# A change to a kernel

A Trainium2 kernel in raw Bass for eight cores. Each change is traced through the code before it is run; then its result is given, and at the end why.

## The inputs

The reference program's inputs, by name, type and shape, before any split over the cores:

~~~text
L0_attn_hidden_states: float32 [8, 2048, 1024]
L0_attn_Wq: float32 [256, 1024]
L0_attn_Wk: float32 [256, 1024]
L0_attn_Wv: float32 [1024, 1024]
L0_attn_Wo: float32 [1024, 1024]
L0_attn_g_weight: float32 [64]
L0_ffn_W1: float32 [4096, 1024]
L0_ffn_b1: float32 [4096]
L0_ffn_W2: float32 [1024, 4096]
L0_ffn_b2: float32 [1024]
~~~

## The kernel

This version passes the check below. Parts that the changes do not touch are left out, as marked.

~~~python
import contextlib
import math
import numpy as np
import concourse.bass as bass
import concourse.mybir as mybir
from concourse.bass_utils import run_bass_kernel_spmd
F32 = mybir.dt.float32
BF16 = mybir.dt.bfloat16
AF = mybir.ActivationFunctionType
ALU = mybir.AluOpType
AX = mybir.AxisListType.X
T = 2048
D = 1024
E = 64
FF = 4096
NT = 16
KD = 8
NI = 32
NJ = 32
SC = 1.0 / math.sqrt(32.0)
BI = 4.0 / math.sqrt(32.0)
KB = 1024
SBUF_BASE = 16512
EMPTIED_BY = {"q": "D", "k": "D", "qk": "D", "qg": "A", "qv": "AD", "s": "A",
              "vk": "AD", "v": "A", "kx": "A", "q2": "A", "vv": "A", "v1": "A", "t": "A",
              "wo": "D", "th": "D"}
TH_SLOT = 26
def ln_tile(i):
    return {0: 5, 1: 6, 2: 8, 3: 9}.get(i, i + 7 if i <= 8 else None)
LN_LATE = {0: 4, 2: 7, 4: 10}
def turned_first(i):
    t = ln_tile(i - 1) if i else None
    return () if t is None else (t,)
def turned_late(i):
    return (LN_LATE[i],) if i in LN_LATE else ()
def own_unit(n):
    if 16 <= n < 28:
        return ("kx", n)
    return ("v", n) if n % 16 == 15 else ("vk", n)
def side_unit(i):
    B, ph = i // 4, i % 4
    if i < 16:
        base = 16 + 4 * (B - 1)
        if B == 0:
            return (None, None, ("qk", 1), ("qg", 1))[ph]
        return (("vv", base), ("qk", B + 1), ("qv", B + 1), ("v1", base + 3))[ph]
    elif B < 7 and ph in (1, 2):
        return (("qk", "qg")[ph - 1], B + 1)
    return None
def side_value(B):
    return 16 + 4 * (B - 2) + 2
def value_unit(n):
    if not 16 <= n < 28:
        return own_unit(n)
    m, r = divmod(n - 16, 4)
    return (("vv", n), ("vv", n - 1), ("qv", m + 2), ("v1", n))[r]
def square_unit(B):
    return ("qv" if 2 <= B <= 4 else "qg", B)
N_FIRST = 17
N_SETUP = 26
# ... lines 61 to 79 left out
UNITS = unit_table()
UID = {u: n for n, u in enumerate(UNITS)}
A_DONE = []
D_DONE = []
# ... lines 84 to 86 left out
PAIR_NO = [(n - UID[("s", 31)]) % 2 for n in range(len(UNITS))]
# ... lines 88 to 91 left out
LAST_ON_PAIR = [max([m for m in range(n) if PAIR_NO[m] == PAIR_NO[n]], default=None)
                for n in range(len(UNITS))]
LOADS = [("a1", n) for n in range(16)] + [("t1", n) for n in range(12)]
# ... lines 95 to 97 left out
LID = {x: n for n, x in enumerate(LOADS)}
STG = [n % 2 for n in range(28)] + [None] * (len(LOADS) - 28)
# ... lines 100 to 103 left out
ORD = [STG[:n + 1].count(STG[n]) for n in range(len(LOADS))]
GP_Q = {3: 1, 6: 2, 10: 3, 14: 4, 18: 5, 22: 6, 26: 7}
GP_LOADS = {8: [0, 1], 25: [16], 26: [17], 30: [18]}
# ... lines 107 to 110 left out
T_PE = 4
# ... lines 112 to 114 left out
def updates(i):
    return i + 1 if i < 15 else i
NU = 16
NG = 2 * NU
PRODUCTS = ("P1", "P7", "P5", "P6", "P2", "P4", "P3")
def up_order():
    order = []
    for g in range(NG):
        for name in PRODUCTS:
            if name not in ("P7", "P4"):
                order.append((g, name))
            elif g >= 2:
                order.append((g - 1, name))
        if g == 0:
            order += [(0, "P7"), (0, "P4")]
    return order + [(NG - 1, "P7"), (NG - 1, "P4")]
UP_NO = {x: n + 1 for n, x in enumerate(up_order())}
DOWN_NO = {}
for _q in (0, 1):
    for _b in ("C11", "C12", "C21", "C22"):
        DOWN_NO[(_q, _b)] = len(DOWN_NO) + 1
for _q in range(2, 8):
    for _b in ("P1", "P5", "P6", "P2", "P7", "P3", "P4"):
        DOWN_NO[(_q, _b)] = len(DOWN_NO) + 1
OUT = []
for _q in range(8):
    _a, _b = 8 * (_q // 4) + _q % 4, 8 * (_q // 4) + 4 + _q % 4
    if _q < 2:
        OUT += [("C11", _a, 0), ("C12", _a, 1), ("C21", _b, 0), ("C22", _b, 1)]
    else:
        OUT += [("C11", _a, 0), ("C22", _b, 1), ("C12", _a, 1), ("C21", _b, 0)]
def out_no(q, name):
    return 4 * q + [x[0] for x in OUT[4 * q:4 * q + 4]].index(name)
LAST_OF = {"C11": "P2", "C22": "P7", "C12": "P3", "C21": "P4"}
ROW_SUM_AT = {21: "T1", 23: "T2", 25: "T4", 27: "T3"}
SIGN_AT = {20: 0, 22: 1, 24: 2, 26: 3, 28: 4, 30: 5}
def build_program():
    nc = bass.Bass("TRN2", target_bir_lowering=False)
    x_d = nc.dram_tensor("x", [T, D], F32, kind="ExternalInput").ap()
    wqk_d = nc.dram_tensor("wqk", [2, 128, KD, 256], F32, kind="ExternalInput").ap()
    wv_d = nc.dram_tensor("wv", [2, KD, 128, 512], F32, kind="ExternalInput").ap()
    wo_d = nc.dram_tensor("wo", [KD, 2, 128, 512], F32, kind="ExternalInput").ap()
    g_d = nc.dram_tensor("g128", [128, 1], F32, kind="ExternalInput").ap()
    w1_d = nc.dram_tensor("w1r", [16, 4, 128, 512], F32, kind="ExternalInput").ap()
    b1_d = nc.dram_tensor("b1r", [128, 32], F32, kind="ExternalInput").ap()
    w2_d = nc.dram_tensor("w2r", [16, 4, 128, 512], F32, kind="ExternalInput").ap()
    b2_d = nc.dram_tensor("b2r", [1, D], F32, kind="ExternalInput").ap()
    out_d = nc.dram_tensor("out", [T, D], F32, kind="ExternalOutput").ap()
    res_scr = nc.dram_tensor("res_scr", [T, D], F32, kind="Internal").ap()
    h_scr = nc.dram_tensor("h_scr", [NJ, 128, 4, 256], BF16, kind="Internal").ap()
    def at(name, shape, dt, off_kb):
        return nc.alloc_sbuf_tensor_at(name, shape, dt,
                                       offset=SBUF_BASE + int(off_kb * KB))
# ... lines 168 to 173 left out
    tx = {("T1", 0): at("tx10", [128, 4, 4, 128], BF16, 60),
          ("T2", 0): at("tx20", [128, 4, 4, 128], BF16, 76),
          ("T4", 0): at("tx40", [128, 4, 4, 128], BF16, 200),
          ("T1", 1): at("tx11", [128, 4, 4, 128], BF16, 84),
          ("T2", 1): at("tx21", [128, 4, 4, 128], BF16, 88),
          ("T4", 1): at("tx41", [128, 4, 4, 128], BF16, 48)}
    hP = [at("hP0", [128, 4, 16, 2, 128], BF16, 148),
          at("hP1", [128, 4, 16, 2, 128], BF16, 116)]
    hst = at("hst", [128, 2, 1024], BF16, 80)
    s5 = at("s5", [128, 2, 512], F32, 180)
    u2 = at("u2", [128, 2, 512], F32, 184)
# ... lines 185 to 195 left out
    res = at("res", [128, 4, 512], F32, 36)
# ... lines 197 to 223 left out
    KX = at("KX", [128, 8, 64], BF16, 196.5)
# ... lines 225 to 231 left out
    C_G, C_EPS, C_BI, C_Z, C_O, C_J = 0, 1, 2, 3, 4, 12
# ... lines 233 to 235 left out
    C_ST = 80
    C_MV = 104
    C_SD = 108
    C_RC = 110
    C_SS = 112
    C_SR = 128
    C_RI = 144
    C_ONES = 256
    def cc(col, n=1):
        return consts[:, col:col + n]
    nc.const_aps.register(F32, 0.0, cc(C_Z))
    nc.const_aps.register(F32, 1.0, cc(C_O))
    pSS = nc.alloc_psum_tensor("pSS", [128, 1024], F32)
    pST = nc.alloc_psum_tensor("pST", [128, 1024], F32)
    pY = nc.alloc_psum_tensor("pY", [128, 1024], F32)
    pW = nc.alloc_psum_tensor("pW", [128, 1024], F32)
    def set_of(g):
        return (pSS, pST) if g == 0 or g % 2 else (pW, pY)
    def set_before(g):
        return {0: None, 1: 0, 2: None}.get(g, g - 2)
    def up_bank(g, name):
        v, w = set_of(g)
        return {"C11": v[:, 0:512], "C12": v[:, 512:1024],
                "C21": w[:, 0:512], "C22": w[:, 512:1024]}[name]
    def down_bank(q, name):
        v, w = (pSS, pST) if q % 2 else (pW, pY)
        return {"C11": v[:, 0:512], "C12": v[:, 512:1024],
                "C21": w[:, 0:512], "C22": w[:, 512:1024]}[name]
    def h_part(q, u, par, half):
        return hP[u // 8][:, q % 4, 2 * (u % 8) + par, half, :]
    def h_parts(q, jh, par, half):
        return hP[jh][:, q % 4, par:16:2, half, :]
    def bank(key, half=0):
        t = (pSS, pW, pY)[PAIR_NO[UID[key]]]
        return t[:, 512 * half:512 * half + 512]
    def banks(key):
        return (pSS, pW, pY)[PAIR_NO[UID[key]]][:]
    ctx = contextlib.ExitStack()
    def S(name):
        return ctx.enter_context(nc.semaphore(name))
    class Ring:
        def __init__(self, name, k):
            self.s = [S(f"{name}{n}") for n in range(k)]
        def inc(self, dma, i):
            dma.then_inc(self.s[i % len(self.s)], 16)
        def wait_done(self, e, i):
            e.wait_ge(self.s[i % len(self.s)], 16 * (i // len(self.s) + 1))
    dC = S("dC"); dB2 = S("dB2"); dX = Ring("dX", 4); dA2 = Ring("dA2", 3)
    dQK = [S("dQK0"), S("dQK1")]; dV0 = [S("dV0a"), S("dV0b")]; dV1 = [S("dV1a"), S("dV1b")]; dWO = S("dWO")
    dQS = S("dQS"); dQP = S("dQP"); dQR = S("dQR"); dYT = Ring("dYT", 2); dXS = Ring("dXS", 2)
    dRS = Ring("dRS", 3); dRL = Ring("dRL", 4); dO = Ring("dO", 4)
    dL = [S(f"dL{n}") for n in range(6)]
    sIO = S("sIO"); gMK = S("gMK"); sMS = S("sMS"); sSU = S("sSU")
    sLB = S("sLB"); sLA = S("sLA"); sLS = S("sLS"); sLR = S("sLR"); sXN = S("sXN")
    pWU = S("pWU"); pYD = S("pYD"); pU = S("pU")
    pTH = S("pTH"); pT = S("pT"); pP = S("pP"); pD = S("pD")
    aT = S("aT"); aW = S("aW"); aYS = S("aYS"); aRS = S("aRS"); aS0 = S("aS0")
    sA1 = S("sA1"); sA1D = S("sA1D"); sA2 = [S("sA2a"), S("sA2d")]; sSG = S("sSG"); sRW = S("sRW"); aG = S("aG")
    aSD = S("aSD"); aS5 = S("aS5"); aU2 = S("aU2")
    aDS = S("aDS"); aD5 = S("aD5"); aDU = S("aDU")
    dQM = S("dQM"); dW = S("dW"); dKF = S("dKF"); dRD = S("dRD"); dRC = S("dRC")
    dNM = S("dNM"); dS1 = S("dS1"); sTR = S("sTR"); sTH = S("sTH"); sTC = S("sTC")
    sWOG = S("sWOG"); sT1 = S("sT1"); sT2 = S("sT2"); sTA = S("sTA")
    dRB = S("dRB"); dRX = S("dRX"); dOE = S("dOE"); dRU = S("dRU")
    dC12 = S("dC12"); dC22 = S("dC22"); sTS = S("sTS")
    sWA = S("sWA"); sWS = S("sWS"); sTW = S("sTW"); sTWA = S("sTWA"); sHA = S("sHA")
    sH = {"S1": S("sH1"), "S2": S("sH2"), "S3": S("sH3"), "S4": S("sH4")}
    dHS = [S("dHS0"), S("dHS1")]; dHL = Ring("dHL", 2)
    def load_done(e, key):
        n = LID[key]
        e.wait_ge(dL[STG[n]], 16 * ORD[n])
    def unit_filled(e, key):
        e.wait_ge(pWU, UID[key] + 1)
    def unit_emptied(e, key):
        if "A" in EMPTIED_BY[key[0]]:
            e.wait_ge(aW, A_DONE[UID[key]])
        if "D" in EMPTIED_BY[key[0]]:
            e.wait_ge(dW, D_DONE[UID[key]])
    def bank_free(e, key):
        m = LAST_ON_PAIR[UID[key]]
        if m is not None:
            unit_emptied(e, UNITS[m])
    def q_ready(e, B):
        unit_emptied(e, ("qk" if B else "q", B))
    def k_ready(e, B):
        unit_emptied(e, ("qk" if B else "k", B))
    TURN = (pW, pSS, pST, pY)
    def product(e, g, name):
        e.wait_ge(pP, UP_NO[(g, name)])
    def down_product(e, q, name):
        e.wait_ge(pD, DOWN_NO[(q, name)])
    def evicted(e, q, name):
        e.wait_ge(dOE, out_no(q, name) + 1)
    def turned(e, t):
        if t < T_PE:
            e.wait_ge(aT, t + 1)
        else:
            unit_emptied(e, ("t", t))
    Q_SHARE = 4
    def values(n):
        return v2[:, n - 16, :] if 16 <= n < 28 else vk[:, n % 2, 0:512]
    def q_block(e, B, heads, done):
        q_ready(e, B)
        for h in heads:
            e.dma_start(out=qblk[16 * h:16 * h + 16, B % 2, h, :],
                        in_=qkT[16 * h:16 * h + 16, B % 2, 0, :]).then_inc(done, 16)
    def sync_stream(e):
        def x_in(t):
            dX.inc(e.dma_start(out=xr[:, t % 4, :],
                               in_=x_d[t * 128:(t + 1) * 128, :]), t)
        def x_next(t):
            e.wait_ge(sXN, t + 1)
            if t == 0:
                e.wait_ge(dQK[0], 16)
            elif t <= 2:
                e.wait_ge(dV0[t - 1], 16)
            if t + 4 < NT:
                x_in(t + 4)
# ... lines 354 to 357 left out
        def q_raw(B):
            q_ready(e, B)
            for g in range(2):
                e.dma_start(out=qf1[64:128, B % 2, g, :],
                            in_=qkT[64 * g:64 * g + 64, B % 2, 0, :]).then_inc(dQR, 16)
        def y_out(i):
            e.wait_ge(dNM, i + 1)
            if i >= 2:
                dYT.wait_done(e, i - 2)
            dYT.inc(e.dma_start(
                out=yT[:, i % 16, 4 * (i // 16):4 * (i // 16) + 4, :],
                in_=ytm[:, i % 2, :].rearrange("p (b i) -> p b i", b=4, i=128),
                transpose=True), i)
        def res_out(c):
            unit_emptied(e, ("wo", 16 + c))
            dRS.inc(e.dma_start(out=res_scr[c * 128:(c + 1) * 128, :],
                                in_=rst[:, c % 3, :]), c)
        for t in range(3):
# ... lines 376 to 393 left out
        for c in (13, 14, 15):
            res_out(c)
        def a2_in(n):
            if n >= 3:
                e.wait_ge(sA2[(n - 3) % 2], (n - 3) // 2 + 1)
            else:
                unit_filled(e, ("wo", 31))
            dA2.inc(e.dma_start(
                out=stg2[n % 3][:].rearrange("p (m f) -> p m f", m=4, f=512),
                in_=w2_d[n].rearrange("m p f -> p m f")), n)
        def spill(u):
            for par in range(2):
                e.wait_ge(aG, 2 * (2 * u + 1) + 1 + par)
                e.dma_start(out=h_scr[2 * u + par].rearrange("p k x -> p (k x)"),
                            in_=hst[:, par, :]).then_inc(dHS[par], 16)
        for n in range(3):
            a2_in(n)
        for f in range(2, NG + 1):
            if 3 <= f < 16:
                a2_in(f)
            if f % 2 == 0:
                spill((f - 2) // 2)
        def res_in(n):
            name, t, dh = OUT[n]
            if n >= 4:
                dO.wait_done(e, n - 4)
            dRL.inc(e.dma_start(out=res[:, n % 4, :],
                                in_=res_scr[t * 128:(t + 1) * 128,
                                            dh * 512:(dh + 1) * 512]), n)
            if n >= 2:
                e.wait_ge(dRX, n - 1)
            dXS.inc(e.dma_start(out=xs[:, n % 2, :],
                                in_=x_d[t * 128:(t + 1) * 128,
                                        dh * 512:(dh + 1) * 512]), n)
        def final_out(n):
            name, t, dh = OUT[n]
            e.wait_ge(dOE, n + 1)
            dO.inc(e.dma_start(out=out_d[t * 128:(t + 1) * 128,
                                         dh * 512:(dh + 1) * 512],
                               in_=res[:, n % 4, :]), n)
        def h_in(q):
            for jh in range(2):
                dHL.inc(e.dma_start(
                    out=hP[jh][:, q % 4, :, :, :].rearrange("p j h t -> p j (h t)"),
                    in_=h_scr[16 * jh:16 * jh + 16, :, q % 4, :].rearrange(
                        "j p x -> p j x")), 2 * (q - 4) + jh)
        e.wait_ge(sT2, 16)
        for c in (13, 14, 15):
            dRS.wait_done(e, c)
        for par in range(2):
            e.wait_ge(dHS[par], 16 * NU)
        for n in range(3):
            res_in(n)
        for n in range(32):
            if n in (0, 4, 12, 16):
                q = {0: 0, 4: 1, 12: 2, 16: 3}[n]
                down_product(e, q, "C22" if q < 2 else "P4")
                h_in(q + 4)
            final_out(n)
            if n + 3 < 32:
                res_in(n + 3)
        for n in range(28, 32):
            dO.wait_done(e, n)
    def gp_stream(e):
        e.iota(tio[:].rearrange("p a b -> p (a b)"), [[1, 128]], base=0,
               channel_multiplier=-1,
               allow_small_or_imprecise_dtypes=True).then_inc(sIO, 1)
# ... lines 461 to 480 left out
        def wo_in(n):
            e.dma_start(
                out=wo[:, 2 * n:2 * n + 2, :].rearrange("p k (h f) -> p (k h) f",
                                                        h=2, f=512),
                in_=wo_d[2 * n:2 * n + 2].rearrange("k h p f -> p (k h) f")
            ).then_inc(dWO, 16)
        def load(n):
            kind, u = LOADS[n]
            before = [m for m in range(n) if STG[m] == STG[n]]
            if before:
                was, wu = LOADS[before[-1]]
                if was == "a1" and wu in A1_DVE:
                    e.wait_ge(sA1D, A1_DVE.index(wu) + 1)
                elif was == "a1":
                    e.wait_ge(sA1, A1_ACT.index(wu) + 1)
                else:
                    e.wait_ge({"t1": sT1, "t2": sT2}[was], wu + 1)
            if kind == "t2" and u < 2:
                e.wait_ge(sA2[1], 7 + u)
            if kind == "t2" and u in (8, 9):
                product(e, NG - 1, "P4")
            src = w1_d[u] if kind in ("a1", "t1") else w2_d[u]
            e.dma_start(out=stg[STG[n]][:].rearrange("p (m f) -> p m f", m=4, f=512),
                        in_=src.rearrange("m p f -> p m f")).then_inc(dL[STG[n]], 16)
# ... lines 505 to 519 left out
            if i == 10:
                e.dma_start(out=b2bc[:], in_=b2_d.broadcast_to([128, D])).then_inc(dB2, 16)
            for n in GP_LOADS.get(i, []):
                load(n)
        for n in range(19, len(LOADS)):
            load(n)
    def vec_stream(e):
        su = [0]
        def pub(ins):
            su[0] += 1
            ins.then_inc(sSU, 1)
        def fence():
            e.wait_ge(sSU, su[0])
        def ln_a(t):
            dX.wait_done(e, t)
            s6 = C_ST + 12 * (t % 2)
            e.bn_stats(cc(s6, 6), xr[:, t % 4, 0:512]).then_inc(sLB, 1)
            e.bn_stats(cc(s6 + 6, 6), xr[:, t % 4, 512:1024]).then_inc(sLB, 1)
            e.wait_ge(sLB, 2 * t + 2)
            e.bn_aggr(cc(C_MV + 2 * (t % 2), 2), cc(s6, 12)).then_inc(sLA, 1)
        def ln_b(t):
            e.wait_ge(sLS, t + 1)
            e.reciprocal(cc(C_RC + t % 2), cc(C_SD + t % 2)).then_inc(sLR, 1)
            if t >= T_PE + 2:
                unit_filled(e, ("t", t - 2))
            elif t >= 2:
                e.wait_ge(pT, t - 1)
            e.wait_ge(sLR, t + 1)
            e.tensor_scalar(xn_tm[:, t % 2, :], xr[:, t % 4, :],
                            cc(C_MV + 2 * (t % 2)), cc(C_RC + t % 2),
                            ALU.subtract, ALU.mult).then_inc(sXN, 1)
# ... lines 551 to 610 left out
        def empty_first(kind, half):
            unit_filled(e, (kind, 0))
            e.tensor_copy(qkT[:, 0, half, :], bank((kind, 0))).then_inc(dW, 1)
        def empty_qk(B):
            unit_filled(e, ("qk", B))
            e.tensor_copy(qkT[:, B % 2, :, :].rearrange("p a t -> p (a t)"),
                          banks(("qk", B))).then_inc(dW, 1)
        def empty_kx(n):
            key = own_unit(n)
            if key[0] == "vk":
                unit_filled(e, key)
                e.tensor_copy(vk[:, n % 2, 512:1024], bank(key, 1)).then_inc(dW, 1)
        def empty_v(B):
            unit_filled(e, ("qv", B))
            e.tensor_copy(values(side_value(B)), bank(("qv", B), 1)).then_inc(dW, 1)
# ... lines 626 to 657 left out
        def rms_and_scale(i):
            b = i % 2
            e.wait_ge(aRS, i + 1)
            ri = cc(C_RI + 8 * b, 8)
            e.reciprocal(ri, cc(C_SR + 8 * b, 8)).then_inc(dRC, 1)
            if i >= 2:
                dYT.wait_done(e, i - 2)
            e.wait_ge(dRC, i + 1)
            e.tensor_tensor(
                ytm[:, b, :].rearrange("p (h f) -> p h f", h=8, f=E),
                pY[:, 512 * b:512 * b + 512].rearrange("p (h f) -> p h f", h=8, f=E),
                ri.unsqueeze(2).broadcast_to([128, 8, E]), ALU.mult).then_inc(dNM, 1)
        def square_sums(i):
            b = i % 2
            e.wait_ge(aYS, i + 1)
            e.tensor_reduce(cc(C_SS + 8 * b, 8),
                            ysq[:].rearrange("p (h f) -> p h f", h=8, f=E),
                            AX, ALU.add).then_inc(dRD, 1)
        def empty_wo(i):
            c = i - 16
            unit_filled(e, ("wo", i))
            if c >= 3:
                dRS.wait_done(e, c - 3)
            if c == 0:
                e.wait_ge(dB2, 16)
            e.tensor_tensor(rst[:, c % 3, :], banks(("wo", i)), b2bc[:],
                            ALU.add).then_inc(dW, 1)
        def abs_sum(key, col):
            load_done(e, key)
            e.tensor_reduce(cc(col), stg[STG[LID[key]]][:], AX, ALU.add,
                            apply_absolute_value=True).then_inc(sA1D, 1)
        def sum_part(i):
            if i in A1_SLOT and A1_SLOT.index(i) in A1_DVE:
                n = A1_SLOT.index(i)
                abs_sum(("a1", n), C_A1 + n)
        def abs_sum2(n):
            dA2.wait_done(e, n)
            e.tensor_reduce(cc(C_A2 + n), stg2[n % 3][:], AX, ALU.add,
                            apply_absolute_value=True).then_inc(sA2[1], 1)
        def threshold(src, n, col):
            e.tensor_scalar(cc(C_TH), src, 1.0 / (FF * D), 1e-8, ALU.mult,
                            ALU.max).then_inc(sTH, 1)
            e.wait_ge(sTH, n + 1)
            e.tensor_scalar(cc(col), cc(C_TH), 0.5, None, ALU.mult).then_inc(sTC, 1)
            e.tensor_scalar(cc(col + 1), cc(C_TH), -0.5, None,
                            ALU.mult).then_inc(sTC, 1)
            e.wait_ge(sTC, 2 * n + 2)
        tern = [0]
        def ternary(dst, key, col, done, part=slice(0, 2048)):
            load_done(e, key)
            src = stg[STG[LID[key]]][:, part]
            dst = dst[:, part]
            e.tensor_single_scalar(dst, src, cc(col + 1), ALU.is_lt).then_inc(sTA, 1)
            tern[0] += 1
            e.wait_ge(sTA, tern[0])
            last = e.scalar_tensor_tensor(dst, src, cc(col), dst, ALU.is_gt,
                                          ALU.subtract)
            if part.stop == 2048:
                last.then_inc(done, 1)
        def ternary1(u, part=slice(0, 2048)):
            if u == 1:
                unit_filled(e, own_unit(31))
            if u == 2:
                for c in (13, 14, 15):
                    dRS.wait_done(e, c)
            if u >= 3:
                product(e, 2 * (u - 3) + 1, "P4")
            ternary(w1c[u % 3][:, 0:4, :].rearrange("p m f -> p (m f)"),
                    ("t1", u), C_T1, sT1, part)
        def sums1(u):
            w = w1c[u % 3]
            e.wait_ge(sT1, u + 1)
            e.tensor_tensor(w[:, 4, :], w[:, 2, :], w[:, 3, :], ALU.add).then_inc(sWA, 1)
            e.wait_ge(sWA, 2 * u + 1)
            e.tensor_tensor(w[:, 5, :], w[:, 4, :], w[:, 0, :],
                            ALU.subtract).then_inc(sWA, 1)
            e.tensor_tensor(w[:, 2, :], w[:, 0, :], w[:, 2, :], ALU.subtract)
            e.wait_ge(sWA, 2 * u + 2)
            e.tensor_tensor(w[:, 6, :], w[:, 1, :], w[:, 5, :],
                            ALU.subtract).then_inc(sWS, 1)
        def ternary2(u):
            load_done(e, ("t2", u))
            e.wait_ge(sSG, u + 1)
            dst = wr[u][:].rearrange("p j f -> p (j f)")
            e.scalar_tensor_tensor(dst, stg[STG[LID[("t2", u)]]][:], cc(C_T2), dst,
                                   ALU.is_gt, ALU.min).then_inc(sT2, 1)
# ... lines 744 to 762 left out
        def add12(g):
            product(e, g, "P3")
            e.wait_ge(aU2, g + 1)
            b = up_bank(g, "C12")
            e.tensor_tensor(b, b, u2[:, g % 2, :], ALU.add).then_inc(dC12, 1)
        def add22(g):
            product(e, g, "P7")
            e.wait_ge(aS5, g + 1)
            m = set_before(g)
            if m is not None:
                e.wait_ge(aG, 2 * m + 2)
            e.tensor_tensor(up_bank(g, "C22"), up_bank(g, "C21"), s5[:, g % 2, :],
                            ALU.add).then_inc(dC22, 1)
# ... lines 776 to 783 left out
        for i in range(NI):
            B = i // 4
# ... lines 786 to 855 left out
        for g in range(2, NG):
# ... lines 857 to 872 left out
            if g == 19:
                e.wait_ge(pTH, 1)
                threshold(up_bank(19, "C22")[:, 0:1], 1, C_T2)
            if g in SIGN_AT:
                ternary2(SIGN_AT[g])
        add22(NG - 1)
        add12(NG - 1)
        def sums2(u, name):
            t1, t2, t4 = (tw[k][:, u, :] for k in ("T1", "T2", "T4"))
            w = wr[u]
            if name == "T1":
                e.wait_ge(sT2, u + 1)
                e.tensor_tensor(t1, w[:, 1, :], w[:, 0, :], ALU.subtract).then_inc(sTWA, 1)
            elif name == "T2":
                e.wait_ge(sTWA, u + 1)
                e.tensor_tensor(t2, w[:, 3, :], t1, ALU.subtract).then_inc(sTW, 1)
            elif name == "T3":
                e.tensor_tensor(w[:, 1, :], w[:, 3, :], w[:, 1, :],
                                ALU.subtract).then_inc(sTW, 1)
            else:
                e.tensor_tensor(t4, w[:, 2, :], t2, ALU.subtract).then_inc(sTW, 1)
        hs = [0]
        def own_sum(ins):
            hs[0] += 1
            ins.then_inc(sHA, 1)
        def sums_h(q, name):
            if q >= 4:
                for jh in range(2):
                    dHL.wait_done(e, 2 * (q - 4) + jh)
            if q > 2:
                down_product(e, q - 1, {"S1": "P5", "S2": "P6", "S4": "P3",
                                        "S3": "P6"}[name])
            e.wait_ge(sHA, hs[0])
            for jh in range(2):
                a11, a12 = (h_parts(q, jh, par, 0) for par in range(2))
                a21, a22 = (h_parts(q, jh, par, 1) for par in range(2))
                s1, s2, s4 = (hS[k][:, 8 * jh:8 * jh + 8, :] for k in ("S1", "S2", "S4"))
                if name == "S1":
                    ins = e.tensor_tensor(s1, a21, a22, ALU.add)
                elif name == "S2":
                    ins = e.tensor_tensor(s2, s1, a11, ALU.subtract)
                elif name == "S3":
                    ins = e.tensor_tensor(a21, a11, a21, ALU.subtract)
                else:
                    ins = e.tensor_tensor(s4, a12, s2, ALU.subtract)
                own_sum(ins)
            e.wait_ge(sHA, hs[0])
            e.sem_inc(sH[name], 1)
        done = 0
        for u in range(len(SIGN_AT), NU):
            ternary2(u)
            while done * 10 < 16 * (u - 5):
                sums2(done, "T1")
                sums2(done, "T2")
                done += 1
        for name in ("S1", "S2", "S3", "S4"):
            sums_h(2, name)
        def out_part(n):
            q = n // 4
            name, t, dh = OUT[n]
            r = res[:, n % 4, :]
            dRL.wait_done(e, n)
            dXS.wait_done(e, n)
            e.tensor_tensor(r, r, xs[:, n % 2, :], ALU.add).then_inc(dRX, 1)
            e.wait_ge(dRX, n + 1)
            if q >= 2 and name == "C22":
                e.wait_ge(aD5, q - 1)
                e.tensor_tensor(r, r, ds5[:], ALU.add).then_inc(dRU, 1)
                e.wait_ge(dRU, 2 * (q - 2) + 1)
            if q >= 2 and name == "C12":
                e.wait_ge(aDU, q - 1)
                e.tensor_tensor(r, r, du2[:], ALU.add).then_inc(dRU, 1)
                e.wait_ge(dRU, 2 * (q - 2) + 2)
            down_product(e, q, name if q < 2 else LAST_OF[name])
            src = "C21" if q >= 2 and name == "C22" else name
            e.tensor_tensor(r, down_bank(q, src), r, ALU.add).then_inc(dOE, 1)
        for n in range(8):
            out_part(n)
        for u in range(NU):
            sums2(u, "T3")
        for u in range(NU):
            sums2(u, "T4")
        for q in range(2, 8):
            more = q + 1 < 8
            if more:
                sums_h(q + 1, "S1")
                sums_h(q + 1, "S2")
                sums_h(q + 1, "S3")
            out_part(4 * q)
            out_part(4 * q + 1)
            out_part(4 * q + 2)
            if more:
                sums_h(q + 1, "S4")
            out_part(4 * q + 3)
    def sca_stream(e):
        e.wait_ge(sSU, 4)
        e.activation(cc(C_J), cc(C_Z), AF.Sqrt)
        def ln_sqrt(t):
            e.wait_ge(sLA, t + 1)
            e.activation(cc(C_SD + t % 2), cc(C_MV + 2 * (t % 2) + 1), AF.Sqrt,
                         bias=cc(C_EPS)).then_inc(sLS, 1)
        def empty_own(n):
            key = own_unit(n)
            unit_filled(e, key)
            if key[0] in ("vk", "v"):
                ins = e.copy(vk[:, n % 2, 0:512], bank(key))
            else:
                ins = e.copy(vk[:, n % 2, 512:1024], bank(key))
            ins.then_inc(aW, 1)
        def empty_turned(t):
            unit_filled(e, ("t", t))
            e.copy(xnT[:, t, :, :].rearrange("p k f -> p (k f)"),
                   banks(("t", t))).then_inc(aW, 1)
        def features_q(n):
            unit_filled(e, ("q2", n))
            e.activation(qf0[:, n % 2, :, :].rearrange("p h f -> p (h f)"),
                         banks(("q2", n)), AF.Square).then_inc(aW, 1)
# ... lines 990 to 1002 left out
        def rms_sqrt(i):
            e.wait_ge(dRD, i + 1)
            e.activation(cc(C_SR + 8 * (i % 2), 8), cc(C_SS + 8 * (i % 2), 8), AF.Sqrt,
                         scale=1.0 / E, bias=cc(C_EPS)).then_inc(aRS, 1)
        def abs_sum(key, col, done):
            load_done(e, key)
            buf = stg[STG[LID[key]]][:]
            e.activation(buf, buf, AF.Abs, accum_out=cc(col)).then_inc(done, 1)
        def sum_part(i):
            if i in A1_SLOT and A1_SLOT.index(i) in A1_ACT:
                n = A1_SLOT.index(i)
                abs_sum(("a1", n), C_A1 + n, sA1)
        def turn_out(t):
            e.wait_ge(pT, t + 1)
            e.copy(xnT[:, t, :, :].rearrange("p k f -> p (k f)"),
                   TURN[t][:]).then_inc(aT, 1)
# ... lines 1019 to 1061 left out
        def seed(g):
            product(e, g, "P1")
            if g == 2:
                unit_emptied(e, ("wo", 30))
            elif g:
                e.wait_ge(aG, 2 * set_before(g) + 2)
            e.copy(up_bank(g, "C21"), up_bank(g, "C11")).then_inc(aSD, 1)
        def keep5(g):
            product(e, g, "P5")
            if g >= 2:
                e.wait_ge(dC22, g - 1)
            e.copy(s5[:, g % 2, :], up_bank(g, "C12")).then_inc(aS5, 1)
        def keep_u2(g):
            product(e, g, "P6")
            if g >= 2:
                e.wait_ge(dC12, g - 1)
            e.copy(u2[:, g % 2, :], up_bank(g, "C21")).then_inc(aU2, 1)
        def gelu(g, par):
            u, p = g // 2, g % 2
            j = 2 * u + par
            if par:
                product(e, g, "P4")
                e.wait_ge(dC22, g + 1)
            else:
                e.wait_ge(dC12, g + 1)
            if p and u:
                e.wait_ge(dHS[par], 16 * u)
            if p:
                dst = hst[:, par, :].rearrange("p (k h t) -> p h k t", k=4, h=2, t=128)
            else:
                dst = hP[j // 16][:, :, j % 16, :, :].rearrange("p k h t -> p h k t")
            e.activation(dst, set_of(g)[par][:].rearrange("p (h k t) -> p h k t",
                                                          h=2, k=4, t=128),
                         AF.Gelu, bias=cc(C_B1 + j)).then_inc(aG, 1)
        def abs_sum2(n):
            dA2.wait_done(e, n)
            buf = stg2[n % 3][:]
            e.activation(buf, buf, AF.Abs, accum_out=cc(C_A2 + n)).then_inc(sA2[0], 1)
        def sign2(u):
            load_done(e, ("t2", u))
            if u == 0:
                e.wait_ge(sTC, 4)
                e.wait_ge(sA2[0], 8)
                e.wait_ge(sA2[1], 8)
            if u == 3:
                for c in (13, 14, 15):
                    dRS.wait_done(e, c)
            if u in (4, 5):
                e.wait_ge(sT2, 4)
            elif u in (6, 7):
                e.wait_ge(sT2, 3)
            elif u >= 8:
                product(e, NG - 1, "P4")
            if u == 15:
                for par in range(2):
                    e.wait_ge(dHS[par], 16 * NU)
            e.activation(wr[u][:].rearrange("p j f -> p (j f)"),
                         stg[STG[LID[("t2", u)]]][:], AF.Sign,
                         bias=cc(C_T2)).then_inc(sSG, 1)
        seed(0)
        keep5(0)
        rms_sqrt(31)
        e.wait_ge(dC, 32)
        keep_u2(0)
        gelu(0, 0)
        gelu(0, 1)
        seed(1)
        keep5(1)
        keep_u2(1)
        for g in range(2, NG):
            seed(g)
            if g % 2 and 3 <= g <= 17:
                abs_sum2(g - 3)
            if g in SIGN_AT:
                sign2(SIGN_AT[g])
            keep5(g)
            gelu(g - 1, 0)
            keep_u2(g)
            gelu(g - 1, 1)
        gelu(NG - 1, 0)
        gelu(NG - 1, 1)
        for u in range(len(SIGN_AT), NU):
            sign2(u)
        for q in range(2, 8):
            down_product(e, q, "P1")
            evicted(e, q - 2, "C21")
            e.copy(down_bank(q, "C21"), down_bank(q, "C11")).then_inc(aDS, 1)
            down_product(e, q, "P5")
            if q > 2:
                evicted(e, q - 1, "C22")
            else:
                e.wait_ge(dC22, NG)
            e.copy(ds5[:], down_bank(q, "C12")).then_inc(aD5, 1)
            down_product(e, q, "P6")
            if q > 2:
                evicted(e, q - 1, "C12")
            else:
                e.wait_ge(dC22, NG)
            e.copy(du2[:], down_bank(q, "C21")).then_inc(aDU, 1)
    def ten_stream(e):
        def proj_q_or_k(dst, B, o):
            hf, t0 = B // 4, 4 * (B % 4)
            for kd in range(KD):
                mm = e.matmul(dst, wqk[:, hf, kd, o:o + 128],
                              xnT[:, t0:t0 + 4, kd, :],
                              start=(kd == 0), stop=(kd == KD - 1))
            return mm
        def proj_v(dst, n):
            hf, c = n // 16, n % 16
            for sem in (dV0, dV1)[hf]:
                e.wait_ge(sem, 16)
            turned(e, c)
            for kd in range(KD):
                mm = e.matmul(dst, xnT[:, c, kd, :], wv[:, hf, kd, :],
                              start=(kd == 0), stop=(kd == KD - 1))
            return mm
# ... lines 1178 to 1190 left out
        def spread_q(n):
            key = ("q2", n)
            B, c4 = n // 4, n % 4
            bank_free(e, key)
            q_ready(e, B)
            for h in range(8):
                mm = e.matmul(banks(key)[:, 128 * h:128 * h + 128],
                              L0[:, h, :, :].rearrange("p o i -> p (o i)"),
                              qkT[:, B % 2, 0, 128 * c4:128 * c4 + 128],
                              start=True, stop=True)
            mm.then_inc(pWU, 1)
        def turn(dst, t):
            e.wait_ge(sXN, t + 1)
            for kd in range(KD):
                mm = e.matmul(dst[:, 128 * kd:128 * kd + 128],
                              xn_tm[:, t % 2, 128 * kd:128 * kd + 128], ident[:],
                              start=True, stop=True)
            return mm
        def turn_unit(t):
            bank_free(e, ("t", t))
            turn(banks(("t", t)), t).then_inc(pWU, 1)
        def first(kind, o):
            key = (kind, 0)
            if kind == "q":
                e.wait_ge(dQK[0], 16)
                for t in range(4):
                    turned(e, t)
            proj_q_or_k(bank(key), 0, o).then_inc(pWU, 1)
# ... lines 1219 to 1283 left out
        def y_within(i):
            b = i % 2
            yb = pY[:, 512 * b:512 * b + 512]
            e.wait_ge(gMK, i + 1)
            for h in range(8):
                mm = e.matmul(yb[:, E * h:E * h + E], Am[:, b, h, :],
                              values(i)[:, E * h:E * h + E], start=False, stop=True,
                              skip_group_check=True)
            mm.then_inc(pYD, 1)
# ... lines 1293 to 1323 left out
        for t in range(T_PE):
            turn(TURN[t][:], t).then_inc(pT, 1)
        first("q", 0)
        first("k", 128)
# ... lines 1328 to 1365 left out
        def up(g, name):
            u, p = g // 2, g % 2
            m = set_before(g)
            if name == "P1":
# ... lines 1370 to 1374 left out
                else:
                    e.wait_ge(aG, 2 * m + 1)
            elif name == "P5":
                e.wait_ge(sWS, u + 1)
# ... lines 1379 to 1388 left out
            elif name == "P2" and g == 19:
                e.wait_ge(aG, 2 * m + 2)
                e.wait_ge(sTR, 2)
                e.matmul(up_bank(g, "C22")[:, 0:1], consts[:, C_ONES:C_ONES + 128],
                         cc(C_S2), start=True, stop=True).then_inc(pTH, 1)
            dst = up_bank(g, {"P1": "C11", "P2": "C11", "P5": "C12", "P3": "C12",
                              "P6": "C21", "P7": "C21", "P4": "C21"}[name])
            blk = {"P1": 0, "P2": 1, "P3": 6, "P4": 3, "P5": 4, "P6": 5, "P7": 2}[name]
            a, b = slice(8 * p, 8 * p + 4), slice(8 * p + 4, 8 * p + 8)
            for kd in range(4):
# ... lines 1399 to 1408 left out
                mm = e.matmul(dst, w1c[u % 3][:, blk, 128 * kd:128 * kd + 128], rows,
                              start=(kd == 0 and name in ("P1", "P5")),
                              stop=(kd == 3), skip_group_check=True)
            mm.then_inc(pP, 1)
        for g in range(NG):
            for name in PRODUCTS:
                if name not in ("P7", "P4"):
                    up(g, name)
                elif g >= 2:
                    up(g - 1, name)
            if g == 0:
                proj_out(29)
                up(0, "P7")
                proj_out(30)
                up(0, "P4")
                proj_out(31)
        up(NG - 1, "P7")
        def plain(q, u):
            e.wait_ge(sT2, u + 1)
            if u == 0:
                e.wait_ge(aG, 2 * NG - 2 + 2 * q)
            for par in range(2):
                for half in range(2):
                    for dh in range(2):
                        name = (("C11", "C12"), ("C21", "C22"))[half][dh]
                        mm = e.matmul(down_bank(q, name), h_part(q, u, par, half),
                                      wr[u][:, 2 * par + dh, :],
                                      start=(u == 0 and par == 0),
                                      stop=(u == NU - 1 and par == 1),
                                      skip_group_check=True)
                        if u == NU - 1 and par == 1:
                            mm.then_inc(pD, 1)
        for blk in range(4):
            for q in range(2):
                for u in range(4 * blk, 4 * blk + 4):
                    plain(q, u)
                    if q == 0 and u == 0:
                        up(NG - 1, "P4")
        def down(q, name):
            if name == "P1":
                evicted(e, q - 2, "C11")
                if q >= 4:
                    for jh in range(2):
                        dHL.wait_done(e, 2 * (q - 4) + jh)
            elif name == "P5":
                evicted(e, q - 2, "C12")
                e.wait_ge(sH["S1"], q - 1)
            elif name == "P6":
                e.wait_ge(aDS, q - 1)
                e.wait_ge(sH["S2"], q - 1)
            elif name == "P7":
                e.wait_ge(aDU, q - 1)
                e.wait_ge(sH["S3"], q - 1)
            elif name == "P3":
                e.wait_ge(aD5, q - 1)
                e.wait_ge(sH["S4"], q - 1)
            elif name == "P4":
                evicted(e, q, "C22")
            dst = down_bank(q, {"P1": "C11", "P2": "C11", "P5": "C12", "P3": "C12",
                                "P6": "C21", "P7": "C21", "P4": "C21"}[name])
            for u in range(NU):
                if q == 2 and name in ("P6", "P7", "P4"):
                    e.wait_ge(sTW, u + 1 + {"P6": 0, "P7": 16, "P4": 32}[name])
                elif q == 2 and name == "P5":
                    e.wait_ge(sTWA, u + 1)
                cols = {"P1": wr[u][:, 0, :], "P2": wr[u][:, 2, :], "P3": wr[u][:, 3, :],
                        "P7": wr[u][:, 1, :], "P5": tw["T1"][:, u, :],
                        "P6": tw["T2"][:, u, :], "P4": tw["T4"][:, u, :]}[name]
                rows = {"P1": h_part(q, u, 0, 0), "P2": h_part(q, u, 1, 0),
                        "P4": h_part(q, u, 1, 1), "P7": h_part(q, u, 0, 1),
                        "P5": hS["S1"][:, u, :], "P6": hS["S2"][:, u, :],
                        "P3": hS["S4"][:, u, :]}[name]
                mm = e.matmul(dst, rows, cols,
                              start=(u == 0 and name in ("P1", "P5")),
                              stop=(u == NU - 1), skip_group_check=True)
            mm.then_inc(pD, 1)
        for q in range(2, 8):
            for name in ("P1", "P5", "P6", "P2", "P7", "P3", "P4"):
                down(q, name)
    with ctx:
# ... lines 1489 to 1495 left out
def kernel(L0_attn_hidden_states, L0_attn_Wq, L0_attn_Wk, L0_attn_Wv,
           L0_attn_Wo, L0_attn_g_weight, L0_ffn_W1, L0_ffn_b1, L0_ffn_W2,
           L0_ffn_b2):
    def f32(a):
        return np.asarray(a, dtype=np.float32)
    def packed(a):
        return np.ascontiguousarray(a)
# ... lines 1503 to 1508 left out
    g128 = packed(np.tile(f32(L0_attn_g_weight), 2).reshape(128, 1))
# ... lines 1510 to 1520 left out
    res = run_bass_kernel_spmd(nc, in_maps, core_ids=list(range(8)))
# ... lines 1522 to 1525 left out
~~~

## The check

Each version is built for the chip and then run in the instruction-level simulator with its race detector on. The run must end, and the outputs must be finite and agree with the reference within bounds. A version can fail by a data race, a semaphore race, a deadlock, NaN or inf, wrong values, a read of memory that it has not written, or a refusal by the build. The simulator fills memory that was never written with NaN and refuses most reads of bytes that still belong to an earlier tile.

## Change 1, to the kernel above

~~~diff
--- before.py
+++ after.py
@@ -147,7 +147,7 @@
     return 4 * q + [x[0] for x in OUT[4 * q:4 * q + 4]].index(name)
 LAST_OF = {"C11": "P2", "C22": "P7", "C12": "P3", "C21": "P4"}
 ROW_SUM_AT = {21: "T1", 23: "T2", 25: "T4", 27: "T3"}
-SIGN_AT = {20: 0, 22: 1, 24: 2, 26: 3, 28: 4, 30: 5}
+SIGN_AT = {20: 0, 22: 1, 24: 2, 26: 3, 28: 4, 29: 5, 30: 6, 31: 7}
 def build_program():
     nc = bass.Bass("TRN2", target_bir_lowering=False)
     x_d = nc.dram_tensor("x", [T, D], F32, kind="ExternalInput").ap()
@@ -288,7 +288,7 @@
     sIO = S("sIO"); gMK = S("gMK"); sMS = S("sMS"); sSU = S("sSU")
     sLB = S("sLB"); sLA = S("sLA"); sLS = S("sLS"); sLR = S("sLR"); sXN = S("sXN")
     pWU = S("pWU"); pYD = S("pYD"); pU = S("pU")
-    pTH = S("pTH"); pT = S("pT"); pP = S("pP"); pD = S("pD")
+    pTH = S("pTH"); pT = S("pT"); pP = S("pP"); pD = S("pD"); pDU = S("pDU")
     aT = S("aT"); aW = S("aW"); aYS = S("aYS"); aRS = S("aRS"); aS0 = S("aS0")
     sA1 = S("sA1"); sA1D = S("sA1D"); sA2 = [S("sA2a"), S("sA2d")]; sSG = S("sSG"); sRW = S("sRW"); aG = S("aG")
     aSD = S("aSD"); aS5 = S("aS5"); aU2 = S("aU2")
@@ -300,7 +300,7 @@
     dC12 = S("dC12"); dC22 = S("dC22"); sTS = S("sTS")
     sWA = S("sWA"); sWS = S("sWS"); sTW = S("sTW"); sTWA = S("sTWA"); sHA = S("sHA")
     sH = {"S1": S("sH1"), "S2": S("sH2"), "S3": S("sH3"), "S4": S("sH4")}
-    dHS = [S("dHS0"), S("dHS1")]; dHL = Ring("dHL", 2)
+    dHS = [S("dHS0"), S("dHS1")]; dHL = Ring("dHL", 8)
     def load_done(e, key):
         n = LID[key]
         e.wait_ge(dL[STG[n]], 16 * ORD[n])
@@ -401,18 +401,8 @@
             dA2.inc(e.dma_start(
                 out=stg2[n % 3][:].rearrange("p (m f) -> p m f", m=4, f=512),
                 in_=w2_d[n].rearrange("m p f -> p m f")), n)
-        def spill(u):
-            for par in range(2):
-                e.wait_ge(aG, 2 * (2 * u + 1) + 1 + par)
-                e.dma_start(out=h_scr[2 * u + par].rearrange("p k x -> p (k x)"),
-                            in_=hst[:, par, :]).then_inc(dHS[par], 16)
-        for n in range(3):
+        for n in range(16):
             a2_in(n)
-        for f in range(2, NG + 1):
-            if 3 <= f < 16:
-                a2_in(f)
-            if f % 2 == 0:
-                spill((f - 2) // 2)
         def res_in(n):
             name, t, dh = OUT[n]
             if n >= 4:
@@ -425,33 +415,11 @@
             dXS.inc(e.dma_start(out=xs[:, n % 2, :],
                                 in_=x_d[t * 128:(t + 1) * 128,
                                         dh * 512:(dh + 1) * 512]), n)
-        def final_out(n):
-            name, t, dh = OUT[n]
-            e.wait_ge(dOE, n + 1)
-            dO.inc(e.dma_start(out=out_d[t * 128:(t + 1) * 128,
-                                         dh * 512:(dh + 1) * 512],
-                               in_=res[:, n % 4, :]), n)
-        def h_in(q):
-            for jh in range(2):
-                dHL.inc(e.dma_start(
-                    out=hP[jh][:, q % 4, :, :, :].rearrange("p j h t -> p j (h t)"),
-                    in_=h_scr[16 * jh:16 * jh + 16, :, q % 4, :].rearrange(
-                        "j p x -> p j x")), 2 * (q - 4) + jh)
         e.wait_ge(sT2, 16)
-        for c in (13, 14, 15):
+        for c in range(13, 16):
             dRS.wait_done(e, c)
-        for par in range(2):
-            e.wait_ge(dHS[par], 16 * NU)
-        for n in range(3):
+        for n in range(32):
             res_in(n)
-        for n in range(32):
-            if n in (0, 4, 12, 16):
-                q = {0: 0, 4: 1, 12: 2, 16: 3}[n]
-                down_product(e, q, "C22" if q < 2 else "P4")
-                h_in(q + 4)
-            final_out(n)
-            if n + 3 < 32:
-                res_in(n + 3)
         for n in range(28, 32):
             dO.wait_done(e, n)
     def gp_stream(e):
@@ -523,6 +491,15 @@
                 load(n)
         for n in range(19, len(LOADS)):
             load(n)
+        for par in range(2):
+            e.wait_ge(dHS[par], 16 * NU)
+        for q in range(4):
+            down_product(e, q, "C22" if q < 2 else "P4")
+            for jh in range(2):
+                dHL.inc(e.dma_start(
+                    out=hP[jh][:, q, :, :, :].rearrange("p j h t -> p j (h t)"),
+                    in_=h_scr[16 * jh:16 * jh + 16, :, q, :].rearrange(
+                        "j p x -> p j x")), 2 * q + jh)
     def vec_stream(e):
         su = [0]
         def pub(ins):
@@ -887,6 +864,10 @@
                 e.wait_ge(sTWA, u + 1)
                 e.tensor_tensor(t2, w[:, 3, :], t1, ALU.subtract).then_inc(sTW, 1)
             elif name == "T3":
+                if u == NU - 1:
+                    down_product(e, 1, "C22")
+                else:
+                    e.wait_ge(pDU, u + 1)
                 e.tensor_tensor(w[:, 1, :], w[:, 3, :], w[:, 1, :],
                                 ALU.subtract).then_inc(sTW, 1)
             else:
@@ -921,12 +902,14 @@
         done = 0
         for u in range(len(SIGN_AT), NU):
             ternary2(u)
-            while done * 10 < 16 * (u - 5):
+            while done < 2 * (u - 7):
                 sums2(done, "T1")
                 sums2(done, "T2")
                 done += 1
         for name in ("S1", "S2", "S3", "S4"):
             sums_h(2, name)
+        for u in range(NU):
+            sums2(u, "T4")
         def out_part(n):
             q = n // 4
             name, t, dh = OUT[n]
@@ -946,12 +929,12 @@
             down_product(e, q, name if q < 2 else LAST_OF[name])
             src = "C21" if q >= 2 and name == "C22" else name
             e.tensor_tensor(r, down_bank(q, src), r, ALU.add).then_inc(dOE, 1)
-        for n in range(8):
+        for n in range(4):
             out_part(n)
         for u in range(NU):
             sums2(u, "T3")
-        for u in range(NU):
-            sums2(u, "T4")
+        for n in range(4, 8):
+            out_part(n)
         for q in range(2, 8):
             more = q + 1 < 8
             if more:
@@ -1118,6 +1101,17 @@
             e.activation(wr[u][:].rearrange("p j f -> p (j f)"),
                          stg[STG[LID[("t2", u)]]][:], AF.Sign,
                          bias=cc(C_T2)).then_inc(sSG, 1)
+        def spill(g, par):
+            if g % 2:
+                e.wait_ge(aG, 2 * g + 1 + par)
+                e.dma_start(out=h_scr[g - 1 + par].rearrange("p k x -> p (k x)"),
+                            in_=hst[:, par, :]).then_inc(dHS[par], 16)
+        def final_out(n):
+            name, t, dh = OUT[n]
+            e.wait_ge(dOE, n + 1)
+            dO.inc(e.dma_start(out=out_d[t * 128:(t + 1) * 128,
+                                         dh * 512:(dh + 1) * 512],
+                               in_=res[:, n % 4, :]), n)
         seed(0)
         keep5(0)
         rms_sqrt(31)
@@ -1130,6 +1124,7 @@
         keep_u2(1)
         for g in range(2, NG):
             seed(g)
+            spill(g - 2, 1)
             if g % 2 and 3 <= g <= 17:
                 abs_sum2(g - 3)
             if g in SIGN_AT:
@@ -1137,12 +1132,19 @@
             keep5(g)
             gelu(g - 1, 0)
             keep_u2(g)
+            spill(g - 1, 0)
             gelu(g - 1, 1)
         gelu(NG - 1, 0)
+        spill(NG - 1, 0)
         gelu(NG - 1, 1)
+        spill(NG - 1, 1)
         for u in range(len(SIGN_AT), NU):
             sign2(u)
+        for n in range(4):
+            final_out(n)
         for q in range(2, 8):
+            if q > 2:
+                final_out(4 * q - 1)
             down_product(e, q, "P1")
             evicted(e, q - 2, "C21")
             e.copy(down_bank(q, "C21"), down_bank(q, "C11")).then_inc(aDS, 1)
@@ -1158,6 +1160,9 @@
             else:
                 e.wait_ge(dC22, NG)
             e.copy(du2[:], down_bank(q, "C21")).then_inc(aDU, 1)
+            for n in range(4 if q == 2 else 4 * q, 4 * q + 3):
+                final_out(n)
+        final_out(31)
     def ten_stream(e):
         def proj_q_or_k(dst, B, o):
             hf, t0 = B // 4, 4 * (B % 4)
@@ -1438,6 +1443,8 @@
                                       skip_group_check=True)
                         if u == NU - 1 and par == 1:
                             mm.then_inc(pD, 1)
+            if q == 1 and u < NU - 1:
+                mm.then_inc(pDU, 1)
         for blk in range(4):
             for q in range(2):
                 for u in range(4 * blk, 4 * blk + 4):
@@ -1468,7 +1475,7 @@
                                 "P6": "C21", "P7": "C21", "P4": "C21"}[name])
             for u in range(NU):
                 if q == 2 and name in ("P6", "P7", "P4"):
-                    e.wait_ge(sTW, u + 1 + {"P6": 0, "P7": 16, "P4": 32}[name])
+                    e.wait_ge(sTW, u + 1 + {"P6": 0, "P4": 16, "P7": 32}[name])
                 elif q == 2 and name == "P5":
                     e.wait_ge(sTWA, u + 1)
                 cols = {"P1": wr[u][:, 0, :], "P2": wr[u][:, 2, :], "P3": wr[u][:, 3, :],
~~~

### Trace

1. The diff, hunk by hunk.
- `SIGN_AT`: u=5 moves to g=29; u=6, 7 enter at g=30, 31. ACT `sign2`, DVE `ternary2`, `wr[5..7]`.
- Semaphores: `pDU` is new; `dHL` ring goes from 2 to 8.
- Sync: `spill`, `final_out`, `h_in` and the `dHS` wait leave; `a2_in` and `res_in` run as plain loops.
- GpSimd: `dHS` waits, then four pairs of `hP` reloads.
- DVE: T3 gets waits on `pDU`/`pD`; T1/T2 pacing changes; T4 moves ahead of `out_part(0)`; T3 moves between `out_part(3)` and `out_part(4)`.
- ACT: issues `spill` and `final_out`.
- TensorE: `plain(1,u)` increments `pDU`; `sTW` offsets for P7 and P4 swap.

2. `SIGN_AT`, progress. Is there a cycle at g=29 to 31? `sign2(7)` follows `seed(31)` and waits for its load, `sT2>=3`, nothing later. `ternary2(7)` waits `sSG>=8`. `keep5(31)` after it does not wait for `ternary2(7)`. The load of t2 7 can wait at most for an earlier t2 in its buffer, the latest being `ternary2(6)` at DVE g=30, which needs `sign2(6)` at ACT g=30. Each of these dependencies points to an earlier iteration, or from DVE to ACT within the same one. Loads that wait on `product(e, NG - 1, "P4")` are u=8, 9, behind 6 and 7 if t2 runs in order; lines 95 to 97 and 100 to 103, which set this, are left out.

3. `SIGN_AT`, bytes. Were `wr[6]`, `wr[7]` safe only because `sign2(6)` used to follow `gelu(31,1)`? The explicit wait is `elif u in (6, 7): e.wait_ge(sT2, 3)`; for u>=8 the code names P4 of the last group, although the old ACT order already implied that. The waits thus name the overlap: u=4, 5 with the t2 3 buffer, u=6, 7 with t2 2. A staging buffer is 8 KiB, two `wr` tiles of 4 KiB. The addresses are left out, so this stays the least visible point.

4. Sync `a2_in`. n=0..2 wait for ("wo",31). n=3 waits `sA2[0]>=1`, n=8 `sA2[1]>=3`, n=15 `sA2[0]>=7`: in each case the abs sum of n-3, the former holder of `stg2[n%3]`. The spills gave no other protection to these buffers.

5. Spills on ACT. g=1: `spill(1,0)` in iteration 2 after `gelu(1,0)`, waiting `aG>=3`; `spill(1,1)` in iteration 3, waiting `aG>=4`, `gelu(1,1)` having been issued in iteration 2. g=29: iterations 30 and 31. g=31: after the loop, `aG>=63` and 64. Rows `h_scr[g-1+par]` cover 0..31. The overwrite of `hst`: `gelu(3,0)` waits `dHS[0]>=16`, whose DMA was issued in iteration 2. Only one DMA per `dHS` semaphore is outstanding, so no mixed increments arise.

6. The removed `dHS` wait on sync. May `res_in` now write over a live `hst`? Sync still waits `sT2>=16`; `ternary2(15)` waits `sSG>=16`; `sign2(15)` waits both `dHS` at 256. The wait survives by that chain.

7. `res_in`/`final_out` pacing. `res_in(n)` waits `dO` of n-4 and `dRX>=n-1`. `final_out` order on ACT: 0..3; q=2 gives 4..10; q=3 gives 11, 12..14; q=7 gives 27, 28..30; then 31. All 32 occur once, in order.
 Cycle test at q=2: `final_out(4)` comes after the `du2` copy, which needs P6 of q=2. P6 needs `aDS>=1`, S2 and T2, none from `out_part(8)`. `out_part(8)` needs `res_in(8)`, hence `final_out(4)`. Before it DVE runs `sums_h(3,...)`, needing P5 and P6 of q=2 only. `final_out(10)` needs `out_part(10)`, so P3 and `aDU>=1`, already given.
 At q=3, `final_out(11)` needs P4 of q=2; P4 needs `dOE>=10` only. `res_in(11)` needs `dO` of 7, already issued. P6 of q=3 waits for `aDS>=2`, later than all of these. No cycle. `dO[n%4]` has one DMA in flight, since `out_part(n)` needs `res_in(n)`, which waited for n-4.

8. `hP` reload on GpSimd. Slots q=0..3 equal the old `(q+4)%4`, and index `2*q+jh` equals the old `2*(q-4)+jh`. With eight semaphores every `wait_done` is 16 on its own semaphore. Readers of slot q: `plain` ends with C22 for q=0, 1; for q=2, 3 P4 is the last product reading the slot, and DVE S4 precedes P3. Source and destination are bf16, so nothing is cast. The `h_scr` rows are complete by `dHS>=256` on both. Each DMA has 128·16 runs of 512 bytes; the Trainium skill ties Pool-queue hangs to too many descriptors for the 16 KiB per-partition carveout. By its split over 16 engines that is about 128 data descriptors per side per engine, a moderate number.

9. `pDU`. `plain(1,u)` runs u=0..3, 4..7, 8..11, 12..15, with `plain(0,u)` earlier. After `plain(1,7)` `pDU`=8, and T3(7) waits 8. For u=15 T3 waits `DOWN_NO[(1,"C22")]`=8, the last matmul. The matmul given `pDU` has no `pD` increment, as u<15. The Trainium skill states that matmuls complete in program order, so the in-place write of `w[:, 1, :]` follows every plain read. Later q=2 products P1, P2, P3 read blocks 0, 2, 3. P7 reads block 1 after `sTW`.

10. `sTW`. New order: T2 1..16, T4 17..32, T3 33..48. P6 waits u+1, P4 u+17, P7 u+33. These match. TensorE runs P7 before P4, and T3 is issued before any q=2 `out_part`, so neither blocks.

11. T1/T2 pacing. u=8 starts from `ternary2(8)`, past P4 of group 31, and does 0, 1; u=11 reaches 8; u=15 reaches `2*8`=16. All 16 are made. `sums2(15)` waits `sT2>=16`, just issued.

12. T4's early place. It reads `t2` written by the same engine. Is that read fenced? `sums_h` stands between, ending with `e.wait_ge(sHA, hs[0])` on instructions younger than the last T2; DVE is strict FIFO by the Trainium skill. What of its destination? Everything of the up phase, the staging and `hst` is dead at `sT2>=16`. The final set is `wr` 64, `tw` 48, `hP` 64, `hS` 12, `res` 8, `xs` 4, `ds5`+`du2` 4 KiB, 204 KiB plus `consts`. The limit is 224 KiB less 16512 bytes and a small reserve, about 212,800 bytes; 208896 plus at least 1536 fits with about 2,400 to spare, so T4 needs no overlap with a live buffer. The addresses are left out.

13. DVE `out_part(4..7)` after T3: they need `dO` 0..3 through `res_in`, and ACT issues those before its q=2 loop. TensorE P1 of q=2 needs `dOE>=1` only. Closed by `for n in range(4): final_out(n)`.

14. Semaphore total is about 116, against the 256 on the core, of which some are reserved. No fault was found. The riskiest new accesses are T3's in-place write, closed by `e.wait_ge(pDU, u + 1)`, and the earlier `wr[6]`, `wr[7]`, closed on the printed side by `e.wait_ge(sT2, 3)`. The forecast is a pass, with the unseen layout as the residual risk.

Verdict before the run: it passes the check (chance of passing: 84 in 100).

### Result

The version passed the check. It also gave the right result on a Trainium2 chip.

## Why change 1 passed

A near version failed with a semaphore race:

~~~text
SemaphoreRace: DVE (I-7000) waits for semaphore $207 dHL0 >= 16, which can be met by Pool (I-8715) (incremented it to 16) and also by Pool (I-8718) (incremented it to 32): on hardware the wait may pass after either.
~~~

From that version to this one:

~~~diff
--- before.py
+++ after.py
@@ -301,5 +301,5 @@
     sWA = S("sWA"); sWS = S("sWS"); sTW = S("sTW"); sTWA = S("sTWA"); sHA = S("sHA")
     sH = {"S1": S("sH1"), "S2": S("sH2"), "S3": S("sH3"), "S4": S("sH4")}
-    dHS = [S("dHS0"), S("dHS1")]; dHL = Ring("dHL", 2)
+    dHS = [S("dHS0"), S("dHS1")]; dHL = Ring("dHL", 8)
     def load_done(e, key):
         n = LID[key]
~~~

The riskiest spot is the reload of `hP` on the Pool queue. The loop `for q in range(4)` issues eight DMAs, held inside it only by `down_product`; the loads of `q=1` do not wait for those of `q=0` to land. `Ring.wait_done` waits for `16 * (i // len(self.s) + 1)`. With a ring of 2, indices 0 and 2 share `dHL0`. The near version's message shows exactly that: the DVE wait for 16 (likely the one in `sums_h(4, "S1")`) can be met by I-8715 or by I-8718, likely the `jh=0` loads of `q=0` and `q=1`. `Ring("dHL", 8)` gives each load its own semaphore, so 16 has one possible source.

The Trainium skill's DMA page gives the hardware rule: two DMAs in flight on one semaphore mix their +1s, so a wait can pass before the first has landed.

The passing kernel also had a ring of 2, with the loads on the sync queue. There `out_part(11)` waits for `res_in(11)`, issued behind both loads on that queue, before DVE reaches its `dHL` wait. The skill says completion is not FIFO per issuing engine, so issue order alone is no guarantee in general; there the loads and `res_in(11)` all span 128 partitions and so all 16 engines, and each engine's increment lands only after its earlier writes.

T3's in-place write is held by `e.wait_ge(pDU, u + 1)`, and for the last unit by `down_product(e, 1, "C22")`.

The trace in hindsight. The forecast was right. Step 8 decided it: "every `wait_done` is 16 on its own semaphore" is the property the near version lacks, though the step did not say why two semaphores would fail, and step 14 ranked T3 and `wr[6]`, `wr[7]` as riskier.

Step 7 is false in "P4 needs `dOE>=10` only": at `q == 2`, P4 also waits `sTW` for 17 to 32, as step 10 says. T4 now precedes `out_part(0)`, so no cycle follows.

Steps 2, 3 and 12 rested on left-out load order or addresses; step 12's byte sum shows only that a layout could fit. The pass shows no fault there in the simulator, and the separate chip run gave the right result.

To carry over. When DMA loads move to another issuing queue, check for each ring semaphore that a later DMA's increment is ordered after the earlier DMA's increment or after the wait that does not count it, or give each load in flight its own semaphore.
